# A change to a kernel

A Trainium2 kernel in raw Bass. Each change is traced through the code before it is run; then its result is given, and at the end why.

## The inputs

From the reference program:

~~~python
kernel_name = 'mk_flamingo_gated_d4_seqx_r8_903d22'
~~~

The reference program's inputs, by name, type and shape:

~~~text
x: float32 [32, 128, 128]
itok_S_0_31: int32 [128]
ctx_1024: float32 [32, 128, 128]
mask_1x1xSxS2_ik0: int32 [1, 1, 128, 128]
g_xattn: float32 [4]
g_ffn: float32 [4]
L0_ffn_phi_w: float32 [2048, 128]
L0_ffn_phi_b: float32 [2048]
L0_ffn_expert_w: float32 [64, 128, 128]
L0_ffn_expert_b: float32 [64, 128]
L1_xattn_Wq: float32 [128, 128]
L1_xattn_bq: float32 [128]
L1_xattn_Wk: float32 [128, 128]
L1_xattn_bk: float32 [128]
L1_xattn_Wv: float32 [128, 128]
L1_xattn_bv: float32 [128]
L1_xattn_Wo: float32 [128, 128]
L1_xattn_bo: float32 [128]
L1_ffn_centroids: float32 [16, 128]
L1_ffn_expert_biases: float32 [16]
L1_ffn_Wr: float32 [16, 128, 128]
L1_ffn_br: float32 [16, 128]
L1_ffn_Ws: float32 [2, 128, 128]
L1_ffn_bs: float32 [2, 128]
L2_ffn_gate_w: float32 [128, 8]
L2_ffn_w1: float32 [8, 128, 512]
L2_ffn_w2: float32 [8, 512, 128]
L3_xattn_Wq: float32 [128, 128]
L3_xattn_bq: float32 [128]
L3_xattn_Wk: float32 [128, 128]
L3_xattn_bk: float32 [128]
L3_xattn_Wv: float32 [128, 128]
L3_xattn_bv: float32 [128]
L3_xattn_Wo: float32 [128, 128]
L3_xattn_bo: float32 [128]
L3_ffn_gate_w: float32 [128, 8]
L3_ffn_gate_b: float32 [8]
L3_ffn_w1: float32 [8, 128, 512]
L3_ffn_b1: float32 [8, 512]
L3_ffn_w2: float32 [8, 512, 128]
L3_ffn_b2: float32 [8, 128]
~~~

## The kernel

This version passes the check below. Parts that the changes do not touch are left out, as marked.

~~~python
import numpy as np
from contextlib import ExitStack
import concourse.bass as bass
from concourse import mybir
F32 = mybir.dt.float32
F32R = mybir.dt.float32r
BF16 = mybir.dt.bfloat16
I32 = mybir.dt.int32
U32 = mybir.dt.uint32
ALU = mybir.AluOpType
ACT = mybir.ActivationFunctionType
AX = mybir.AxisListType
B, S, D = 32, 128, 128
GB = 4
NG = B // GB
GD = GB * D
EPS = 1e-5
NL, NP = 64, 32
NE_L0 = NL * NP
H, HD = 16, 8
NR = 16
# ... lines 22 to 29 left out
        self.eng, self.sem, self.base, self.k = eng, sem, 0, 0
# ... lines 31 to 57 left out
    def sb(self, name, shape, dt=F32):
        return self.ctx.enter_context(self.nc.sbuf_tensor(f"{self.name}_{name}", shape, dt))
    def bank(self, name, dt=F32):
        return self.ctx.enter_context(self.nc.psum_tensor(f"{self.name}_{name}", [128, 512], dt))
    def sem(self, name):
        self.sems.append(self.nc.alloc_semaphore(f"{self.name}_{name}"))
        return self.sems[-1]
    def block(self):
        return self.ctx.enter_context(self.nc.Block())
class Front:
    def __init__(self, st, p):
        self.st, self.p = st, p
        self.xn = [st.sb(f"xn{u}", [128, GB, D]) for u in range(2)]
        self.xnT = [st.sb(f"xnT{u}", [128, GD]) for u in range(2)]
        self.ps = st.bank("frontT")
        self.xn_ready = st.sem("xn_ready")
        self.xn_used = st.sem("xn_used")
        self.xnT_ps = st.sem("xnT_ps")
        self.xnT_ready = st.sem("xnT_ready")
        self.xnT_used = st.sem("xnT_used")
    def vector(self, eng, n, u, counted=True):
        nc, p = self.st.nc, self.p
        if counted:
            eng.wait_ge(self.xn_used, n + 1)
# ... lines 82 to 87 left out
    def tensor(self, eng, n, u):
        nc = self.st.nc
        eng.wait_ge(self.xn_ready, n + 1)
        eng.wait_ge(self.xnT_ready, n + 1)
        for j in range(GB):
            ins = nc.tensor.transpose(self.ps[:, j * D:(j + 1) * D], self.xn[u][:, j, :], self.p.ident[:])
        ins.then_inc(self.xnT_ps, 1)
    def scalar(self, eng, n, u, counted=True):
        nc = self.st.nc
        eng.wait_ge(self.xnT_ps, n + 1)
        if counted:
            eng.wait_ge(self.xnT_used, n + 1)
        nc.scalar.activation(self.xnT[u][:], self.ps[:], ACT.Copy).then_inc(self.xnT_ready, 1)
def stand(eng, waited):
    eng.sem_inc(waited, 1)
def credit(eng, *pairs):
    for sem, n in pairs:
        eng.sem_inc(sem, n)
class Tail:
    STEPS = 3
    def __init__(self, st, p):
        self.st, self.p = st, p
        self.stats = st.sb("bn", [128, GB, 6])
        self.mv = st.sb("mv", [128, 2, GB, 2])
        self.var_ready = st.sem("var_ready")
# ... lines 113 to 132 left out
    def hand_over(self, eng, n, u):
# ... lines 134 to 136 left out
        nc.vector.tensor_scalar(self.mv[:, u, :, 1], self.mv[:, u, :, 1], EPS, None, ALU.add)\
            .then_inc(self.var_ready, 1)
    def gpsimd(self, eng, n, u):
        nc, p = self.st.nc, self.p
        eng.wait_ge(self.var_ready, n + 2)
        nc.gpsimd.tensor_tensor(p.rstd[:, bass.ds(n * GB, GB)], self.mv[:, u, :, 1], p.mhalf[:, 0:GB], ALU.pow)\
            .then_inc(self.rstd_done, 1)
# ... lines 144 to 172 left out
def stage_a(nc, p, d):
    PB, RP = 16, 6
    NK, NQ4 = S // PB, S // 4
    with Stage(nc, "A") as st:
        xn = [st.sb(f"xn{u}", [128, GB, D]) for u in range(2)]
        xnT = st.sb("xnT", [128, S, B])
# ... lines 179 to 186 left out
        front = [st.bank(f"front{u}") for u in range(2)]
# ... lines 188 to 224 left out
        def _(g):
# ... lines 226 to 234 left out
            for n in range(NG):
                g.wait_ge(s["var_ready"], n + 1)
# ... lines 237 to 248 left out
        def _(v):
            steps = Steps(v, s["v_step"])
# ... lines 251 to 258 left out
            def hand_over(n, counted):
                cols = slice(n * GB, (n + 1) * GB)
# ... lines 261 to 295 left out
            added, known = {}, {}
# ... lines 297 to 309 left out
        def _(a):
            a.wait_ge(s["g_in"], 32)
            nc.scalar.activation(p.gate[:], graw[:], ACT.Tanh).then_inc(s["gate_ready"], 1)
            for n in range(NG):
                a.wait_ge(s["xT_ps"], n + 1)
                nc.scalar.activation(xnT[:, :, n * GB:(n + 1) * GB].rearrange("p s b -> p b s"),
                                     front[n % 2][:].rearrange("p (b s) -> p b s", b=GB), ACT.Copy).then_inc(s["xT_ready"], 1)
# ... lines 317 to 321 left out
        def _(t):
# ... lines 323 to 334 left out
            for h in range(S // 16):
# ... lines 336 to 338 left out
                for k in range(4 * h, 4 * h + 4):
                    if k >= RP:
                        t.wait_ge(s["y_out_a" if k % 2 else "y_out_v"], (k - RP) // 2 + 1)
# ... lines 342 to 346 left out
class FrontHalves:
    def __init__(self, st, p, one=False):
        self.st, self.p, self.at = st, p, int(one)
        self.xn = [st.sb(f"xn{u}", [128, GB, D]) for u in range(2)]
# ... lines 351 to 367 left out
    def tensor(self, eng, n, u, first):
        nc = self.st.nc
        eng.wait_ge(self.xn_ready, n + 1)
        if not first:
            eng.wait_ge(self.halves, n)
        for j in range(GB):
            ins = nc.tensor.transpose(self.ps[:, j * D:(j + 1) * D], self.xn[u][:, j, :], self.p.ident[:])
        ins.then_inc(self.xnT_ps, 1)
    def scalar(self, eng, n, u):
        eng.wait_ge(self.xnT_ps, n + 1)
        self.st.nc.scalar.activation(self.hi[u][:], self.ps[:], ACT.Copy).then_inc(self.hi_ready, 1)
# ... lines 379 to 382 left out
class SoftUnit:
    def __init__(self, st, size, probs_used, phiT, bias3, every, ring=4, delay=1, banks=2):
        self.st, self.size, self.ng, self.RING, self.delay = st, size, 512 // size, ring, delay
# ... lines 386 to 404 left out
    def bank(self, k):
        return self.banks[k % len(self.banks)]
    def grouped(self, k):
        return self.E[k % self.RING][:].rearrange("p (n q) -> p n q", q=self.size)
    def scalar_split(self, q):
        cols = slice(q * 512, (q + 1) * 512)
        self.st.nc.scalar.activation(self.hi[:, cols], self.raw[:, cols], ACT.Copy).then_inc(self.phi_hi, 1)
    def vector_split(self, eng, q):
        cols = slice(q * 512, (q + 1) * 512)
# ... lines 414 to 416 left out
    def tensor_logits(self, eng, k, x, p):
        q, bank, last = k % NQ, self.bank(k)[:], k - len(self.banks)
        nc, cols = self.st.nc, slice(q * 512, (q + 1) * 512)
# ... lines 420 to 425 left out
        xhi, xlo = x
        nc.tensor.matmul(bank, xhi, self.hi[:, cols], start=True, stop=False)
        nc.tensor.matmul(bank, xlo, self.hi[:, cols], start=False, stop=False)
        ins = nc.tensor.matmul(bank, xhi, self.lo[:, cols], start=False, stop=self.bias3 is None)
# ... lines 430 to 432 left out
    def vector(self, eng, k):
        nc, before = self.st.nc, k - self.delay
# ... lines 435 to 454 left out
    def scalar_exp(self, eng, k):
# ... lines 456 to 462 left out
        for g in range(self.ng):
            cols = slice(g * self.size, (g + 1) * self.size)
            ins = nc.scalar.activation(e[:, cols], self.bank(k)[:, cols], ACT.Exp, bias=self.m[:, k % 4, g:g + 1])
        ins.then_inc(self.exp_done, 1)
    def gpsimd(self, eng, k):
        e = self.grouped(k)
        eng.wait_ge(self.inverse_done, k + 1)
        self.st.nc.gpsimd.tensor_tensor(e, e, self.r[:, k % 2, :].unsqueeze(2)
                                        .to_broadcast([128, self.ng, self.size]), ALU.mult).then_inc(self.probs_ready, 1)
NQ = NE_L0 // 512
UG = GB * NQ
def stage_b1(nc, p, d, XtT):
    LAG, DELAY = 5, 2
    NU = NG * UG
    with Stage(nc, "B1") as st:
        front = FrontHalves(st, p)
        probs_used = st.sem("probs_used")
        soft = SoftUnit(st, NP, probs_used, p.phiT[0], p.bias3, 2, 8, DELAY, 3)
        acc = [st.bank(f"acc{q}") for q in range(NQ)]
# ... lines 482 to 532 left out
        def _(t):
# ... lines 534 to 538 left out
            def dispatch(k):
                t.wait_ge(soft.probs_ready, k + 3)
                nc.tensor.matmul(acc[k % NQ][:], front.xn[k // UG % 2][:, k % UG // NQ, :], soft.E[k % soft.RING][:],
                                 start=False, stop=False, skip_group_check=True).then_inc(probs_used, 1)
            for k in range(NU):
# ... lines 544 to 546 left out
                cols = slice(w // NQ * 128, (w // NQ + 1) * 128)
# ... lines 548 to 557 left out
def stage_mid(nc, p, d, XtT, yn):
    NC = NE_L0 // 128
    with Stage(nc, "M") as st:
        eb = st.sb("eb", [NL, 128])
# ... lines 562 to 567 left out
        ew_in, tr, v_step, var_ready, rs_ready = st.sem("ew_in"), st.sem("tr"), st.sem("v_step"), st.sem("var"), st.sem("rs")
# ... lines 569 to 573 left out
        def _(sp):
            sp.dma_start(eb[:], d["expert_b"]).then_inc(ew_in, 16)
# ... lines 576 to 579 left out
        def _(g):
            for u in range(2):
                half = slice(u * NC // 2, (u + 1) * NC // 2)
                g.wait_ge(var_ready, u + 1)
# ... lines 584 to 588 left out
            for q in range(4):
                cols = slice(q * 512, (q + 1) * 512)
                nc.gpsimd.tensor_tensor(p.phiT[1][:, cols], p.phiT[1][:, cols], bc[:, cols], ALU.subtract)
        @block.vector
        def _(v):
            steps = Steps(v, v_step)
            for u in range(2):
# ... lines 596 to 608 left out
                nc.vector.tensor_scalar(variance, variance, EPS, None, ALU.add).then_inc(var_ready, 1)
            for u in range(2):
                v.wait_ge(rs_ready, u + 1)
                for c in range(u * NC // 2, (u + 1) * NC // 2):
                    nc.vector.tensor_scalar(xtn[:, c, :], xt[:, c, :], mv[:, c, 0:1], rs[:, c:c + 1],
                                            ALU.subtract, ALU.mult).then_inc(norm, 1)
# ... lines 615 to 628 left out
        def _(t):
# ... lines 630 to 640 left out
            for q in range(4):
                t.wait_ge(back, q + 1)
                for c in range(4 * q, 4 * q + 4):
                    cols = slice((c % 4) * 128, (c % 4 + 1) * 128)
                    nc.tensor.matmul(ybanks[q][:, cols], sel[:, c * 128:(c + 1) * 128], eb[:], start=True, stop=False,
                                     skip_group_check=True)
# ... lines 647 to 651 left out
def stage_b2(nc, p, d, yn, Yt):
    LAG, DELAY = 4, 2
    NU = NG * UG
    with Stage(nc, "B2") as st:
        front, tail = FrontHalves(st, p, one=True), Tail(st, p)
# ... lines 657 to 661 left out
        v_step = st.sem("v_step")
# ... lines 663 to 724 left out
        def _(a):
# ... lines 726 to 730 left out
            def move(k):
                a.wait_ge(ct_ready, k + 1 + soft.RING)
                a.wait_ge(ct_used, k + 1)
                nc.scalar.activation(CT[k % 2][:], ct_ps[k % 2][:], ACT.Copy).then_inc(ct_moved, 1)
# ... lines 735 to 746 left out
        def _(t):
# ... lines 748 to 756 left out
            def combine(k):
                n, j, q = k // UG, k % UG // NQ, k % NQ
                if k % UG == 0 and n >= 2:
                    t.wait_ge(tail.var_ready, n)
# ... lines 761 to 765 left out
            for k in range(NU):
# ... lines 767 to 769 left out
                cols = slice(w // NQ * 128, (w // NQ + 1) * 128)
# ... lines 771 to 785 left out
class Route:
    R = B * S
# ... lines 788 to 792 left out
        self.st, self.p, nc = st, p, st.nc
# ... lines 794 to 825 left out
    def prepare(self, g):
# ... lines 827 to 835 left out
        nc.gpsimd.tensor_tensor(self.rw[:], self.rw[:], self.rw0[:], ALU.subtract).then_inc(self.const_done, 1)
# ... lines 837 to 872 left out
    def ranks(self, t, m, bank):
        nc, M = self.st.nc, self.M16[m % 2]
        t.wait_ge(self.M_ready, m + 1)
        nc.tensor.matmul(bank[:, 0:GB * NX], self.strict16[:], M[:].rearrange("p b e -> p (b e)"), start=True, stop=False,
                         skip_group_check=True)
        for j in range(GB):
            ins = nc.tensor.matmul(bank[:, (j + 1) * NX:(GB + 1) * NX].rearrange("p (b e) -> p b e", e=NX), self.ones16[:],
                                   M[:, j:j + 1, :].to_broadcast([128, GB - j, NX]), start=False, stop=(j == GB - 1),
                                   skip_group_check=True)
        return ins
    PICKS, PARTS = 13, 18
    def choose(self, m, i, bank):
        nc, u = self.st.nc, m % 2
        cols = slice(m * GB, (m + 1) * GB)
# ... lines 887 to 917 left out
def stage_attn(nc, p, d, name, gate, rope, first, route=None, keyed=False):
# ... lines 919 to 929 left out
    for use in (["x", "const"] if keyed else ["const"]) + FIRST:
        if (use, 0) not in turn_of:
# ... lines 932 to 944 left out
    for use, m in (("logits", NG - 2), ("out", NG - 1), ("ranks", NG - 2)):
        if route or use == "out":
            turn_of[use, m] = len(turn_of)
    with Stage(nc, name) as st:
        xn = [st.sb(f"xn{u}", [128, GB, D]) for u in range(2)]
        xnT = st.sb("xnT", [128, GD])
# ... lines 951 to 970 left out
        E = [st.sb(f"E{i}", [128, 512]) for i in range(4)]
        PT = [st.sb(f"PT{i}", [128, 512]) for i in range(4)]
        rinv = [st.sb(f"rinv{i}", [128, 128]) for i in range(2)]
        OT = [st.sb(f"OT{u}", [128, GD]) for u in range(2)]
        tail = Tail(st, p)
# ... lines 976 to 1006 left out
        def _(sp):
# ... lines 1008 to 1013 left out
            sp.dma_start(W_all[:], d[f"{name}_W"]).then_inc(s["w_in"], 16)
            sp.dma_start(bias_all[:], d[f"{name}_b"]).then_inc(s["w_in"], 16)
            if rope:
                sp.dma_start(tab_all[:], d["rope"]).then_inc(s["w_in"], 16)
            sp.dma_start(bo[:], d[f"{name}_bo"].to_broadcast([128, 128])).then_inc(s["w_in"], 16)
            sp.dma_start(mi[:], d[f"{name}_mask"]).then_inc(s["w_in"], 16)
            sp.wait_ge(s["w_in"], 16 * NW)
# ... lines 1021 to 1032 left out
            def put_keys(n):
                u = n % 2
                sp.wait_ge(s["k_split"], n + 1)
                for i, part in enumerate((hi["k"], lo["k"])):
                    sp.dma_start(split_d["k"][u][i], part[:].bitcast(F32)).then_inc(s["k_put"], 16)
# ... lines 1038 to 1052 left out
            for n in range(NG):
                if n < 2:
                    sp.wait_ge(s["zeroed"], n + 1)
# ... lines 1056 to 1068 left out
        def _(g):
            def zero(u):
                if first:
                    nc.gpsimd.memset(p.KS[u][:].bitcast(F32), 0.0).then_inc(s["zeroed"], 1)
                else:
                    g.sem_inc(s["zeroed"], 1)
# ... lines 1075 to 1093 left out
            g.wait_ge(s["zeroed"], 2)
            zero_rest(1)
            g.wait_ge(s["QS_zeroed"], 2)
            def fold(e):
# ... lines 1098 to 1100 left out
                nc.gpsimd.tensor_tensor(wf[:], wr[:], wb[:], ALU.subtract).then_inc(s["w_diff"], 1)
# ... lines 1102 to 1125 left out
        def _(v):
            steps = Steps(v, s["v_step"])
# ... lines 1128 to 1135 left out
            if keyed:
                v.sem_inc(s["k_sum"], 1)
                v.wait_ge(s["aux_full"], 1)
                nc.vector.tensor_copy(xnT[:], aux[0][:]).then_inc(free(0), 1)
            v.wait_ge(s["w_in"], 16 * NW)
# ... lines 1141 to 1143 left out
            def take(use, n):
# ... lines 1145 to 1147 left out
                if use == "x":
                    nc.vector.tensor_copy(xnT[:], bank[:]).then_inc(free(a), 1)
# ... lines 1150 to 1185 left out
            def divide(b):
                n, cols = b // GB, slice((b % GB) * 128, (b % GB + 1) * 128)
# ... lines 1188 to 1243 left out
            for n in range(NG):
                for w in range(UG):
# ... lines 1246 to 1273 left out
                    if n and route and w == NORMALISE:
                        v.wait_ge(tail.rstd_done, n + 2)
                        v.wait_ge(tail.var_ready, n + 1)
# ... lines 1277 to 1290 left out
        def _(a):
            def upper(k, n):
                a.wait_ge(s[k + "_sum"], n + 1)
                if n:
                    a.wait_ge(s[k + "_put"], n * 32)
                nc.scalar.activation(hi[k][:], t1[k][:], ACT.Copy).then_inc(s[k + "_hi"], 1)
# ... lines 1297 to 1305 left out
            def move(k):
# ... lines 1307 to 1309 left out
                nc.scalar.activation(PT[k % 4][:], pt[k % 2][:], ACT.Copy).then_inc(s["pt_moved"], 1)
# ... lines 1311 to 1315 left out
            def put_q(n):
# ... lines 1317 to 1319 left out
                for i, part in enumerate((hi["q"], lo["q"])):
                    a.dma_start(split_d["q"][n % 2][i], part[:].bitcast(F32)).then_inc(s["q_put"], 16)
            def move_rows(m):
# ... lines 1323 to 1326 left out
                nc.scalar.activation(xrT[:], aux[t % 2][:], ACT.Copy).then_inc(free(t), 1)
# ... lines 1328 to 1348 left out
        def _(t):
            def put(use, n):
# ... lines 1351 to 1355 left out
                if use == "x":
                    for j in range(GB):
                        ins = nc.tensor.transpose(bank[:, j * 128:(j + 1) * 128], xn[u][:, j, :], p.ident[:])
                elif use == "v":
# ... lines 1360 to 1362 left out
                else:
# ... lines 1364 to 1368 left out
                    ins = nc.tensor.matmul(bank[:], W[f"W{use}T"][:], (xnT if use[0] == "q" else cT[u])[:],
# ... lines 1370 to 1379 left out
            def put_route(use, m):
# ... lines 1381 to 1392 left out
                elif use == "logits":
# ... lines 1394 to 1413 left out
            def attend(k):
# ... lines 1415 to 1421 left out
                for at, weights in ((0, VZ[n % 2][:, j, :]), (128, OZ[:])):
                    for c in range(NHG):
                        ins = nc.tensor.matmul(pp[b % 2][c * HW:(c + 1) * HW, at:at + 128],
                                               weights[:, hg * 128 + c * HW:hg * 128 + (c + 1) * HW],
                                               PT[k % 4][:, c * 128:(c + 1) * 128], start=(hg == 0 and at == 0),
                                               stop=(hg == NHG - 1), skip_group_check=True)
# ... lines 1428 to 1430 left out
            t.wait_ge(s["w_in"], 16 * NW)
# ... lines 1432 to 1475 left out
class Router:
    STEPS = 9
    def __init__(self, st, p, name, ne, over_chosen):
        self.st, self.p, self.name, self.ne, self.over_chosen = st, p, name, ne, over_chosen
# ... lines 1480 to 1485 left out
        self.G = [st.sb(f"G{u}", [128, GB, ne]) for u in range(2)]
        self.GT = [st.sb(f"GT{u}", [128, 128]) for u in range(2)]
# ... lines 1488 to 1491 left out
        self.G_ready, self.GT_ps, self.GT_ready, self.G_used = s("G_ready"), s("GT_ps"), s("GT_ready"), s("G_used")
# ... lines 1493 to 1500 left out
    def tensor(self, eng, n, xT):
        nc = self.st.nc
        eng.wait_ge(self.GT_ready, n + 1)
        for j in range(GB):
            ins = nc.tensor.matmul(self.ps[:, j * self.ne:(j + 1) * self.ne], xT[:, j * 128:(j + 1) * 128], self.W[:],
                                   start=True, stop=True)
        ins.then_inc(self.logits, 1)
# ... lines 1508 to 1510 left out
    def choose(self, eng, n, steps):
# ... lines 1512 to 1520 left out
        nc.vector.tensor_tensor(self.E[:], L, self.top[:, :, 0:1].to_broadcast([128, GB, ne]), ALU.subtract)\
# ... lines 1522 to 1524 left out
        for j in range(GB):
            ins = nc.vector.match_replace(out=self.mr[:, j, :], in_to_replace=self.rv[:, j, :],
                                          in_values=self.L[:, j, :], imm_value=TAKEN)
        steps.link(ins)
    def weigh(self, eng, n, u, steps):
        nc, ne = self.st.nc, self.ne
        eng.wait_ge(self.exp, n + 1)
        if not self.over_chosen:
            steps.link(nc.vector.tensor_reduce(self.r[:], self.E[:], AX.X, ALU.add))
        steps.link(nc.vector.scalar_tensor_tensor(self.E[:], self.mr[:, :, 0:ne], TAKEN, self.E[:],
                                                  ALU.is_equal, ALU.mult))
        if self.over_chosen:
            steps.link(nc.vector.tensor_reduce(self.r[:], self.E[:], AX.X, ALU.add))
        steps.link(nc.vector.reciprocal(self.r[:], self.r[:]))
        nc.vector.tensor_tensor(self.G[u][:], self.E[:], self.r[:].unsqueeze(2).to_broadcast([128, GB, ne]), ALU.mult)\
            .then_inc(self.G_ready, 1)
        eng.wait_ge(self.G_ready, n + 1)
    VSTEPS = 7
    def scalar_exp(self, eng, n):
        eng.wait_ge(self.diff, n + 1)
        self.st.nc.scalar.activation(self.E[:], self.E[:], ACT.Exp).then_inc(self.exp, 1)
    def tensor_turn(self, eng, n, u):
        eng.wait_ge(self.G_ready, n + 1)
        stand(eng, self.turn_waited)
        self.st.nc.tensor.transpose(self.ps[0:GB * self.ne, 128:256], self.G[u][:].rearrange("p a e -> p (a e)"),
                                    self.p.ident[:]).then_inc(self.GT_ps, 1)
    def scalar_turn(self, eng, n, u):
        eng.wait_ge(self.GT_ps, n + 1)
# ... lines 1553 to 1575 stand in the diff
            sp.dma_start(bs[64:65, :, :], d["L1F_bs"]).then_inc(s["w_in"], 16)
            rt.load(sp, d)
            sp.dma_start(WrT[:], d["L1F_WrT"]).then_inc(s["w_in"], 16)
            sp.wait_ge(s["zeroed"], 1)
            for j in range(GB):
                sp.dma_start(blk[j * NR:(j + 1) * NR, j * D:(j + 1) * D], d["L1F_br"]).then_inc(s["blk_in"], 16)
            route.fill(sp, d)
        @block.gpsimd
# ... lines 1584 to 1605 stand in the diff
            nc.vector.memset(rt.GT[1][64:65, :], 1.0)
            v.wait_ge(s["w_in"], 48)
            v.wait_ge(s["zeroed"], 1)
            steps.link(nc.vector.tensor_tensor(Ws[:, 0, :], Ws[:, 0, :], Ws[:, 1, :], ALU.add))
            steps.link(nc.vector.tensor_scalar(Ws[:, 0, :], Ws[:, 0, :], 0.5, None, ALU.mult))
            steps.link(nc.vector.tensor_tensor(bs[64:65, 0, :], bs[64:65, 0, :], bs[64:65, 1, :], ALU.add))
# ... lines 1612 to 1679 stand in the diff
            rt.tensor(t, 0, front.xnT[0])
# ... lines 1681 to 1714 stand in the diff
def stage_l2_attn(nc, p, d, xf, L):
    SCALE = float(np.sqrt(D // 16))
    with Stage(nc, "A2") as st:
        tail = Tail(st, p)
        cT, cN = st.sb("cT", [128, B, S]), st.sb("cN", [128, B, D])
        negm, sums = st.sb("negm", [128, 2, GB]), st.sb("sums", [128, 4, GB])
        xn, xnT, E, PT = ([st.sb(f"{k}{u}", [128, GD]) for u in range(2)] for k in ("xn", "xnT", "E", "PT"))
        W, rot = st.sb("W", [128, NX]), [st.sb(f"rot{u}", [128, GD]) for u in range(2)]
        front, routed = st.bank("front"), st.bank("routed")
        sc, pt, po = ([st.bank(f"{k}{u}") for u in range(2)] for k in ("sc", "pt", "po"))
        s = {k: st.sem(k) for k in ("cT_in0", "cT_in1", "cN_in0", "cN_in1", "v_step", "xn_ready", "xnT_ps", "xnT_ready",
                                    "sc_ready", "max_ready", "exp_done", "pt_ready", "pt_moved", "po_ready", "x_new",
                                    "W_in", "xf_last", "xf_ready", "xfT_ps", "rot_ready", "logits", "L_ready")}
        block = st.block()
        FIRST = 2 * GB
        TURN, PICK = 6, 7
        def normalise(ops, out, n):
            for j in range(GB):
                b = n * GB + j
                ins = ops.tensor_scalar(out(j), p.X[:, b, :], p.mean[:, b:b + 1], p.rstd[:, b:b + 1],
                                        ALU.subtract, ALU.mult)
            return ins
        def xn_of(n):
            return lambda j: xn[n % 2][:, j * D:(j + 1) * D]
        @block.sync
        def _(sp):
            sp.dma_start(cT[:, 0:FIRST, :], d["ctxT"][:, 0:FIRST, :]).then_inc(s["cT_in0"], 16)
            sp.dma_start(cN[:, 0:FIRST, :], d["ctx"][:, 0:FIRST, :]).then_inc(s["cN_in0"], 16)
# ... lines 1743 to 1746 left out
        def _(g):
            credit(g, (tail.rstd_done, 2))
# ... lines 1749 to 1755 left out
        def _(v):
            steps = Steps(v, s["v_step"])
            credit(v, (tail.var_ready, 1))
# ... lines 1759 to 1797 left out
            v.wait_ge(tail.var_ready, NG + 1)
            normalise(nc.vector, lambda j: xf[:, (NG - 1) * GB + j, :], NG - 1).then_inc(s["xf_last"], 1)
        @block.scalar
        def _(a):
            for t in range(NG + PICK):
                if t < NG:
# ... lines 1804 to 1806 left out
                    nc.scalar.activation(xnT[t % 2][:], front[:], ACT.Copy).then_inc(s["xnT_ready"], 1)
                if 0 <= t - 2 < NG:
# ... lines 1809 to 1812 left out
                    nc.scalar.activation(PT[n % 2][:], pt[n % 2][:], ACT.Copy).then_inc(s["pt_moved"], 1)
                if 0 <= t - PICK < NG:
                    n = t - PICK
                    a.wait_ge(s["logits"], n + 1)
                    nc.scalar.activation(L[:, n * GB:(n + 1) * GB, :],
                                         routed[:, 0:GB * NX].rearrange("p (b e) -> p b e", e=NX), ACT.Copy)\
                        .then_inc(s["L_ready"], 1)
                if 0 <= t - 1 < NG:
# ... lines 1821 to 1824 left out
                    for j in range(GB):
                        nc.scalar.activation(E[n % 2][:, j * 128:(j + 1) * 128], sc[n % 2][:, j * 128:(j + 1) * 128], ACT.Exp,
                                             bias=negm[:, n % 2, j:j + 1], scale=SCALE,
                                             accum_out=sums[:, n % 4, j:j + 1]).then_inc(s["exp_done"], 1)
                if 0 <= t - TURN < NG:
                    n = t - TURN
                    a.wait_ge(s["xfT_ps"], n + 1)
                    nc.scalar.activation(rot[n % 2][:], routed[:], ACT.Copy).then_inc(s["rot_ready"], 1)
        @block.tensor
        def _(t_):
            for t in range(NG + PICK):
                n0, n1, n2, n3, turned, picked = t, t - 1, t - 2, t - 3, t - TURN, t - PICK
                if n0 < NG:
                    t_.wait_ge(s["xn_ready"], n0 + 1)
                    if n0:
                        t_.wait_ge(s["xnT_ready"], n0)
                    for j in range(GB):
                        ins = nc.tensor.transpose(front[:, j * 128:(j + 1) * 128], xn[n0 % 2][:, j * 128:(j + 1) * 128],
# ... lines 1843 to 1852 left out
                if 0 <= n1 < NG:
                    t_.wait_ge(s["xnT_ready"], n1 + 1)
# ... lines 1855 to 1857 left out
                    for j in range(GB):
                        ins = nc.tensor.matmul(sc[n1 % 2][:, j * 128:(j + 1) * 128], xnT[n1 % 2][:, j * 128:(j + 1) * 128],
# ... lines 1860 to 1887 left out
def stage_l2_ffn(nc, p, d, gate, route, xn, L, key):
    NP2 = B // 2
    SL = NX * CAP
# ... lines 1891 to 1895 left out
    with Stage(nc, "F2") as st:
        tail = Tail(st, p)
        rot = [st.sb(f"rot{i}", [128, GD]) for i in range(2)]
        xg = st.sb("xg", [128, B, SL])
        w1, w2 = st.sb("w1", [128, NX, FF]), st.sb("w2", [128, NX, FC, 128])
        hT = [st.sb(f"hT{i}", [128, GD]) for i in range(2 * FC)]
# ... lines 1902 to 1904 left out
        iota, upper = st.sb("iota", [128, 2 * SL]), st.sb("upper", [128, 128])
        m = st.sb("m", [128, B])
        G, chosen, slot = st.sb("G", [128, B * NX]), st.sb("chosen", [128, B * NX]), st.sb("slot", [128, B * NX])
        work = [st.sb(f"work{i}", [128, S]) for i in range(RW)]
        PT = [st.sb(f"PT{i}", [128, S]) for i in range(RW)]
# ... lines 1910 to 1912 left out
        khi = st.sb("khi", [128, GD], F32R)
        k_d = nc.dram_tensor("F2_ksplit", (2, 128, GD), F32, kind="Internal").ap()
# ... lines 1915 to 1918 left out
        s = {k: st.sem(k) for k in (
            "w_in", "c_in", "v_step", "diff", "exp", "probs", "probs_T",
# ... lines 1921 to 1925 left out
        def _(sp):
# ... lines 1927 to 1931 left out
            sp.dma_start(w1[:], d["F2_w1"]).then_inc(s["w_in"], 16)
            sp.dma_start(w2[:], d["F2_w2"]).then_inc(s["w_in"], 16)
            sp.wait_ge(s["k_split"], 1)
            for i, part in enumerate((khi[:].bitcast(F32), rot[0][:])):
                sp.dma_start(k_d[i], part).then_inc(s["k_put"], 16)
# ... lines 1937 to 1943 left out
        def _(g):
            credit(g, (tail.rstd_done, 2))
            g.wait_ge(s["k_hi"], 1)
            nc.gpsimd.tensor_tensor(rot[0][:].bitcast(F32R), rot[0][:], khi[:].bitcast(F32), ALU.subtract).then_inc(s["k_split"], 1)
# ... lines 1948 to 1957 left out
        def _(v):
            steps = Steps(v, s["v_step"])
# ... lines 1960 to 1987 left out
            nc.vector.tensor_copy(G[:], yb[1][:, B * NX:2 * B * NX]).then_inc(s["G_ready"], 1)
# ... lines 1989 to 2029 left out
        def _(a):
# ... lines 2031 to 2035 left out
            nc.scalar.activation(khi[:], rot[0][:], ACT.Copy).then_inc(s["k_hi"], 1)
# ... lines 2037 to 2040 left out
            def take_turned(i):
# ... lines 2042 to 2046 left out
                nc.scalar.activation(WT[i % 2][:], gb[0][:], ACT.Copy).then_inc(s["WT_ready"], 1)
                a.wait_ge(s["y_turned"], i + 1)
                nc.scalar.activation(rot[i % 2][:], gb[1][:], ACT.Copy).then_inc(s["yT_ready"], 1)
# ... lines 2050 to 2063 left out
        def _(t):
# ... lines 2065 to 2078 left out
            nc.tensor.matmul(ob[1][:, 0:B * NX], upper[:], chosen[:], start=True, stop=True).then_inc(s["ranked"], 1)
# ... lines 2080 to 2087 left out
            def first(q, c):
# ... lines 2089 to 2121 left out
            def put_back(i):
# ... lines 2123 to 2125 left out
                for j in range(2):
                    for c in range(2):
                        cols = slice((2 * j + c) * 128, (2 * j + c + 1) * 128)
# ... lines 2129 to 2133 left out
            t.wait_ge(s["w_in"], 32)
# ... lines 2135 to 2147 left out
def stage_l3_ffn(nc, p, d, name, gate, out, route):
# ... lines 2149 to 2152 left out
    with Stage(nc, name) as st:
# ... lines 2154 to 2157 left out
        blk = st.sb("blk", [GB * NX, GD])
# ... lines 2159 to 2164 left out
        both = st.sb("both", [128, TOPK, B, NX])
        G = st.sb("G", [128, B, NX])
        GT = st.sb("GT", [GB * NX, NG, 128])
# ... lines 2168 to 2192 left out
        def _(sp):
            sp.dma_start(consts[:], d[name + "_consts"]).then_inc(s["c_in"], 16)
            sp.wait_ge(route.w1_put, 16 * NX)
            sp.dma_start(w1[:], route.w1_d.rearrange("e p f -> p e f")).then_inc(s["w_in"], 16)
            sp.wait_ge(s["zeroed"], 1)
            for j in range(GB):
                sp.dma_start(blk[j * NX:(j + 1) * NX, j * D:(j + 1) * D], d[name + "_b2"]).then_inc(s["blk_in"], 16)
# ... lines 2200 to 2224 left out
        def _(g):
            nc.gpsimd.memset(blk[:], 0.0).then_inc(s["zeroed"], 1)
# ... lines 2227 to 2238 left out
        def _(v):
            steps = Steps(v, s["v_step"])
# ... lines 2241 to 2254 left out
            nc.vector.tensor_tensor(dif[:], mx[:, 1, :], mx[:, 0, :], ALU.subtract).then_inc(s["diff"], 1)
# ... lines 2256 to 2292 left out
            nc.vector.tensor_tensor(G[:], both[:, 0, :, :], both[:, 1, :, :], ALU.add).then_inc(s["G_ready"], 1)
# ... lines 2294 to 2300 left out
            def initial(n):
                v.wait_ge(s["init_ps"], n + 1)
                xn = xgroup(p, n)
# ... lines 2304 to 2319 left out
            v.wait_ge(s["w_in"], 16)
# ... lines 2321 to 2330 left out
            def total(n):
                v.wait_ge(s["part_sum"], n + 1)
                v.wait_ge(s["scaled"], n + 1)
                cols = slice(n * GB, (n + 1) * GB)
                nc.vector.tensor_tensor(xgroup(p, n), yl[0][:, cols, :], yl[1][:, cols, :], ALU.add).then_inc(s["x_new"], 1)
# ... lines 2336 to 2347 left out
        def _(a):
            a.dma_start(w2[:], d[name + "_w2"].rearrange("p e c o -> p e (c o)")).then_inc(s["w2_in"], 16)
            for m in LAST:
                a.wait_ge(s["rows_ps"], m - LAST[0] + 1)
                nc.scalar.activation(xT[m % 2][:], hb[m % 2][:], ACT.Copy).then_inc(s["xT_done"], 1)
# ... lines 2353 to 2355 left out
            for u in range(2):
                nc.scalar.activation(GT[:, u * GB:(u + 1) * GB, :], hb[u][0:GB * NX, :].rearrange("p (n t) -> p n t", t=128),
                                     ACT.Copy).then_inc(s["GT_ready"], 1)
# ... lines 2359 to 2363 left out
            def leave(i):
# ... lines 2365 to 2367 left out
                nc.scalar.activation(ys[i % RY][:], yb[i % 2][:, 0:D], ACT.Copy).then_inc(s["y_out"], 1)
# ... lines 2369 to 2373 left out
            for n in range(NG):
                a.wait_ge(yl_in[n], 32)
                for j in range(GB):
                    b = n * GB + j
                    ins = nc.scalar.activation(yl[1][:, b, :], yl[1][:, b, :], ACT.Copy,
                                               scale=gsc[:, 1, b:b + 1])
                ins.then_inc(s["scaled"], 1)
        @block.tensor
        def _(t):
# ... lines 2383 to 2395 left out
            t.wait_ge(s["GT_ready"], 2)
            t.wait_ge(s["blk_in"], 64)
# ... lines 2398 to 2402 left out
            def first(i):
# ... lines 2404 to 2420 left out
            def initial(n):
                if n:
                    t.wait_ge(s["init_used"], n)
                nc.tensor.matmul(initb[:], GT[:, n, :], blk[:], start=True, stop=True).then_inc(s["init_ps"], 1)
# ... lines 2425 to 2459 left out
        def sb(name, shape, dt=F32, at=ctx):
            return at.enter_context(nc.sbuf_tensor(name, shape, dt))
# ... lines 2462 to 2571 left out
~~~

## The check

Each version is built for the chip and then run in the instruction-level simulator with its race detector on. The run must end, and the outputs must be finite and agree with the reference within bounds. A version can fail by a data race, a semaphore race, a deadlock, NaN or inf, wrong values, a read of memory that it has not written, or a refusal by the build. The simulator fills memory that was never written with NaN and refuses most reads of bytes that still belong to an earlier tile.

## Change 1, to the kernel above

~~~diff
--- before.py
+++ after.py
@@ -1553,23 +1553,38 @@
         k = GB * self.ne
         self.st.nc.scalar.activation(self.GT[u][0:k, :], self.ps[0:k, 128:256], ACT.Copy).then_inc(self.GT_ready, 1)
 def stage_l1_ffn(nc, p, d, route):
-    NO, NA, RP, SH = NR // 4, NR - NR // 4, 6, 3
+    NQ, RP, RB = NR // 4, 6, 4
+    NA = NQ - 1
+    GIVEN, OWN, ADDS = NA * GB, 4 * GB, 2 * GB + 2
     with Stage(nc, "F1") as st:
         front, tail = Front(st, p), Tail(st, p)
         rt = Router(st, p, "L1F", NR, False)
         WrT = st.sb("WrT", [128, NR, 128])
+        Whi = st.sb("Whi", [128, NR, 128], F32R)
+        Wlo = st.sb("Wlo", [128, NR, 128], F32R)
+        xhi = [st.sb(f"xhi{u}", [128, GD], F32R) for u in range(2)]
+        xlo = [st.sb(f"xlo{u}", [128, GD], F32R) for u in range(2)]
         Ws = st.sb("Ws", [128, 2, 128])
         blk = st.sb("blk", [GB * NR + 1, GD])
         bs = st.sb("bs", [65, 2, 128])
         acc = [st.sb(f"acc{u}", [128, GB, D]) for u in range(2)]
         given = [st.sb(f"given{u}", [128, GD]) for u in range(2)]
         part = [st.sb(f"part{i}", [128, GD]) for i in range(RP)]
-        db = [st.bank(f"ownb{i}") for i in range(2)]
-        ab = [st.bank(f"givenb{i}") for i in range(3)]
+        lanes = st.sb("lanes", [128, GB, GD])
+        ab = [st.bank(f"givenb{i}") for i in range(RB)]
+        db = st.bank("ownb")
         sh = st.bank("shared")
-        s = {k: st.sem(k) for k in ("w_in", "blk_in", "zeroed", "v_step", "ws_ready", "e_ready", "own_used", "given_used",
-                                    "given_added", "given_taken")}
+        s = {k: st.sem(k) for k in ("w_in", "blk_in", "zeroed", "v_step", "ws_ready", "w_hi", "w_lo", "x_hi", "x_lo",
+                                    "given_ready", "own_ready", "sh_ready", "sh_added", "own_used", "given_used", "given_added",
+                                    "given_taken")}
         block = st.block()
+        def lower(v, n, u):
+            v.wait_ge(s["x_hi"], n + 1)
+            nc.vector.tensor_tensor(xlo[u][:], front.xnT[u][:], xhi[u][:].bitcast(F32), ALU.subtract)\
+                .then_inc(s["x_lo"], 1)
+        def upper(a, n, u):
+            a.wait_ge(front.xnT_ready, n + 2)
+            nc.scalar.activation(xhi[u][:], front.xnT[u][:], ACT.Copy).then_inc(s["x_hi"], 1)
         @block.sync
         def _(sp):
             sp.dma_start(Ws[:], d["L1F_WsT"]).then_inc(s["w_in"], 16)
@@ -1584,22 +1599,36 @@
         def _(g):
             nc.gpsimd.memset(blk[:], 0.0).then_inc(s["zeroed"], 1)
             credit(g, (tail.rstd_done, 2))
-            credit(g, (s["given_added"], RP))
+            credit(g, (s["given_added"], ADDS))
+            for i in range(NQ):
+                g.wait_ge(s["w_hi"], i + 1)
+                nc.gpsimd.tensor_tensor(Wlo[:, 4 * i:4 * i + 4, :], WrT[:, 4 * i:4 * i + 4, :],
+                                        Whi[:, 4 * i:4 * i + 4, :].bitcast(F32), ALU.subtract).then_inc(s["w_lo"], 1)
             def group(n, u, first, more):
+                for j in range(GB):
+                    g.wait_ge(s["given_used"], n * GIVEN + NA * j + 2 + RB)
+                    g.wait_ge(s["given_added"], n * ADDS + 2 * j + ADDS)
+                    nc.gpsimd.tensor_tensor(lanes[:, j, :], part[NA * j % RP][:], part[(NA * j + 1) % RP][:], ALU.add)\
+                        .then_inc(s["given_added"], 1)
+                    g.wait_ge(s["given_used"], n * GIVEN + NA * j + 3 + RB)
+                    g.wait_ge(s["given_added"], n * ADDS + 2 * j + 1 + ADDS)
+                    nc.gpsimd.tensor_tensor(lanes[:, j, :], lanes[:, j, :], part[(NA * j + 2) % RP][:], ALU.add)\
+                        .then_inc(s["given_added"], 1)
+                    if j == 2 and not first:
+                        tail.gpsimd(g, n - 1, 1 - u)
+                g.wait_ge(s["given_added"], n * ADDS + 2 * GB + ADDS)
+                nc.gpsimd.tensor_tensor(lanes[:, :, 0:256], lanes[:, :, 0:256], lanes[:, :, 256:512], ALU.add)\
+                    .then_inc(s["given_added"], 1)
                 g.wait_ge(s["given_taken"], n + 1)
-                for m in range(1, NA):
-                    g.wait_ge(s["given_used"], n * NA + m + 4)
-                    g.wait_ge(s["given_added"], n * (NA - 1) + m - 1 + RP)
-                    nc.gpsimd.tensor_tensor(given[u][:], part[0][:] if m == 1 else given[u][:], part[m % RP][:], ALU.add)\
-                        .then_inc(s["given_added"], 1)
-                    if m == 8 and not first:
-                        tail.gpsimd(g, n - 1, 1 - u)
+                g.wait_ge(s["given_added"], n * ADDS + 2 * GB + 1 + ADDS)
+                nc.gpsimd.tensor_tensor(given[u][:].rearrange("p (a o) -> p a o", a=GB), lanes[:, :, 0:128],
+                                        lanes[:, :, 128:256], ALU.add).then_inc(s["given_added"], 1)
             over_groups_skewed(g, group)
             tail.gpsimd(g, NG - 1, 1)
         @block.vector
         def _(v):
             steps = Steps(v, s["v_step"])
-            credit(v, (tail.var_ready, 1), (s["own_used"], 3), (s["given_taken"], 2))
+            credit(v, (tail.var_ready, 1), (s["own_used"], 4), (s["sh_added"], 1), (s["given_taken"], 2))
             front.vector(v, 0, 0)
             rt.start(v, steps)
             nc.vector.memset(rt.GT[0][64:65, :], 1.0)
@@ -1612,68 +1641,80 @@
             steps.link(nc.vector.tensor_scalar(blk[64:65, :].rearrange("p (a o) -> p a o", a=GB),
                                                bs[64:65, 0:1, :].to_broadcast([1, GB, D]), 0.5, None, ALU.mult))
             v.sem_inc(s["ws_ready"], 1)
+            lower(v, 0, 0)
             rt.vector(v, 0, 0, steps)
             def finish(n, u):
                 xg = xgroup(p, n)
-                v.wait_ge(s["given_added"], (n + 1) * (NA - 1) + RP)
+                v.wait_ge(s["given_added"], (n + 2) * ADDS)
+                v.wait_ge(s["sh_added"], n + 2)
                 nc.vector.tensor_tensor(acc[u][:], acc[u][:], given[u][:].rearrange("p (a o) -> p a o", a=GB), ALU.add)\
                     .then_inc(s["given_taken"], 1)
                 v.wait_ge(s["given_taken"], n + 3)
                 tail.vector(v, n, u, steps, nc.vector.scalar_tensor_tensor(xg, acc[u][:], p.gate[:, 5:6], xg,
                                                                            ALU.mult, ALU.add))
-            def own(n, u, k, i):
-                v.wait_ge(s["e_ready"], k + 4 * i + 5)
-                v.wait_ge(s["own_used"], n * (NO + 1) + i + 4)
-                for j in range(GB):
-                    ins = nc.vector.scalar_tensor_tensor(acc[u][:, j, :], db[i % 2][:, j * 128:(j + 1) * 128],
-                                                         rt.G[u][:, j, 4 * i + 3:4 * i + 4], acc[u][:, j, :],
-                                                         ALU.mult, ALU.add)
-                ins.then_inc(s["own_used"], 1)
+            def own(n, u, j):
+                v.wait_ge(s["own_ready"], n * GB + j + 1)
+                for e in range(4):
+                    if e:
+                        v.wait_ge(s["own_used"], n * OWN + 4 * j + e + 4)
+                    before = acc[u][:, j, :] if e else front.xn[u][:, j, :]
+                    nc.vector.scalar_tensor_tensor(acc[u][:, j, :], db[:, e * 128:(e + 1) * 128],
+                                                   rt.G[u][:, j, NA * 4 + e:NA * 4 + e + 1], before,
+                                                   ALU.mult, ALU.add).then_inc(s["own_used"], 1)
+            def add_shared(n, u):
+                v.wait_ge(s["sh_ready"], n + 1)
+                v.wait_ge(s["own_used"], n * OWN + OWN + 4)
+                nc.vector.tensor_tensor(acc[u][:], sh[:].rearrange("p (a o) -> p a o", a=GB), acc[u][:], ALU.add)\
+                    .then_inc(s["sh_added"], 1)
             def group(n, u, first, more):
-                k = n * (NR + 1)
                 if more:
                     front.vector(v, n + 1, 1 - u)
-                v.wait_ge(s["e_ready"], k + SH + 1)
-                nc.vector.tensor_tensor(acc[u][:], sh[:].rearrange("p (a o) -> p a o", a=GB), front.xn[u][:], ALU.add)\
-                    .then_inc(s["own_used"], 1)
-                own(n, u, k, 0)
+                own(n, u, 0)
                 if not first:
                     finish(n - 1, 1 - u)
-                own(n, u, k, 1)
+                own(n, u, 1)
                 if more:
+                    lower(v, n + 1, 1 - u)
                     rt.choose(v, n + 1, steps)
-                own(n, u, k, 2)
+                own(n, u, 2)
                 if more:
                     rt.weigh(v, n + 1, 1 - u, steps)
-                own(n, u, k, 3)
+                own(n, u, 3)
+                add_shared(n, u)
             over_groups_skewed(v, group, steps, 2 * (rt.VSTEPS + tail.STEPS))
-            v.wait_ge(s["own_used"], NG * (NO + 1) + 3)
             finish(NG - 1, 1)
         @block.scalar
         def _(a):
             credit(a, (front.xnT_ready, 1), (rt.GT_ready, 1))
             front.scalar(a, 0, 0)
+            upper(a, 0, 0)
+            a.wait_ge(s["w_in"], 48)
+            for i in range(NQ):
+                nc.scalar.activation(Whi[:, 4 * i:4 * i + 4, :], WrT[:, 4 * i:4 * i + 4, :], ACT.Copy)\
+                    .then_inc(s["w_hi"], 1)
             rt.scalar_exp(a, 0)
             def group(n, u, more):
                 a.wait_ge(rt.G_ready, n + 1)
-                for m in range(NA):
-                    if m == 1:
+                for j in range(GB):
+                    a.wait_ge(s["given_added"], n * ADDS + 2 * j + (8 if j >= 2 else 6))
+                    for q in range(NA):
+                        k = NA * j + q
+                        a.wait_ge(s["given_ready"], n * GIVEN + k + 1)
+                        for c in range(4):
+                            ins = nc.scalar.activation(part[k % RP][:, c * D:(c + 1) * D], ab[k % RB][:, c * D:(c + 1) * D],
+                                                       ACT.Copy, scale=rt.G[u][:, j, 4 * q + c:4 * q + c + 1])
+                        ins.then_inc(s["given_used"], 1)
+                    if j == 0:
                         rt.scalar_turn(a, n, u)
-                    e = m // 3 * 4 + m % 3
-                    a.wait_ge(s["e_ready"], n * (NR + 1) + e + (1 if e < SH else 2))
-                    a.wait_ge(s["given_added"], n * (NA - 1) + (m + 1 if m < RP else max(m - RP, 1) + RP))
-                    for j in range(GB):
-                        ins = nc.scalar.activation(part[m % RP][:, j * D:(j + 1) * D], ab[m % 3][:, j * D:(j + 1) * D],
-                                                   ACT.Copy, scale=rt.G[u][:, j, e:e + 1])
-                    ins.then_inc(s["given_used"], 1)
-                    if m == 4 and more:
-                        front.scalar(a, n + 1, 1 - u)
-                    if m == 9 and more:
+                        if more:
+                            front.scalar(a, n + 1, 1 - u)
+                            upper(a, n + 1, 1 - u)
+                    if j == 2 and more:
                         rt.scalar_exp(a, n + 1)
             over_groups(a, group)
         @block.tensor
         def _(t):
-            credit(t, (front.xn_used, 2), (front.xnT_used, 2), (s["given_used"], 3))
+            credit(t, (front.xn_used, 2), (front.xnT_used, 2), (s["given_used"], RB))
             front.tensor(t, 0, 0)
             t.wait_ge(rt.in_, 32)
             t.wait_ge(front.xnT_ready, 2)
@@ -1681,34 +1722,45 @@
             t.wait_ge(s["w_in"], 48)
             t.wait_ge(s["blk_in"], 64)
             t.wait_ge(s["ws_ready"], 1)
+            t.wait_ge(s["w_lo"], NQ)
+            def product(u, q, j, bank):
+                cols = slice(j * 128, (j + 1) * 128)
+                hi_w = Whi[:, 4 * q:4 * q + 4, :].rearrange("p e o -> p (e o)")
+                lo_w = Wlo[:, 4 * q:4 * q + 4, :].rearrange("p e o -> p (e o)")
+                nc.tensor.matmul(bank[:], xlo[u][:, cols], hi_w, start=True, stop=False)
+                nc.tensor.matmul(bank[:], xhi[u][:, cols], lo_w, start=False, stop=False)
+                return nc.tensor.matmul(bank[:], xhi[u][:, cols], hi_w, start=False, stop=True)
+            def given_of(n, u, j, q):
+                k = NA * j + q
+                t.wait_ge(s["given_used"], n * GIVEN + k + 1)
+                product(u, q, j, ab[k % RB]).then_inc(s["given_ready"], 1)
+            def own_of(n, u, j):
+                t.wait_ge(s["own_used"], n * OWN + 4 * j + 4)
+                product(u, NA, j, db).then_inc(s["own_ready"], 1)
+            def shared(n, u):
+                t.wait_ge(rt.GT_ready, n + 2)
+                t.wait_ge(s["sh_added"], n + 1)
+                for j in range(GB):
+                    nc.tensor.matmul(sh[:, j * 128:(j + 1) * 128], front.xnT[u][:, j * 128:(j + 1) * 128], Ws[:, 0, :],
+                                     start=(j == 0), stop=False, skip_group_check=True)
+                nc.tensor.matmul(sh[:], rt.GT[u][0:65, :], blk[:], start=False, stop=True, skip_group_check=True)\
+                    .then_inc(s["sh_ready"], 1)
             def group(n, u, more):
-                k = n * (NR + 1)
-                for e in range(NR):
-                    if e == SH:
-                        rt.tensor_turn(t, n, u)
-                        t.wait_ge(rt.GT_ready, n + 2)
-                        t.wait_ge(s["own_used"], n * (NO + 1) + 1)
-                        for j in range(GB):
-                            nc.tensor.matmul(sh[:, j * 128:(j + 1) * 128], front.xnT[u][:, j * 128:(j + 1) * 128], Ws[:, 0, :],
-                                             start=(j == 0), stop=False, skip_group_check=True)
-                        nc.tensor.matmul(sh[:], rt.GT[u][0:65, :], blk[:], start=False, stop=True, skip_group_check=True)\
-                            .then_inc(s["e_ready"], 1)
-                    i, m = e // 4, e // 4 * 3 + e % 4
-                    if e % 4 < 3:
-                        t.wait_ge(s["given_used"], n * NA + m + 1)
-                    else:
-                        t.wait_ge(s["own_used"], n * (NO + 1) + i + 3)
-                    bank = ab[m % 3] if e % 4 < 3 else db[i % 2]
-                    for j in range(GB):
-                        ins = nc.tensor.matmul(bank[:, j * 128:(j + 1) * 128],
-                                               front.xnT[u][:, j * 128:(j + 1) * 128], WrT[:, e, :], start=True, stop=True)
-                    ins.then_inc(s["e_ready"], 1)
-                    if e == 4 and more:
+                t.wait_ge(s["x_lo"], n + 1)
+                rt.tensor_turn(t, n, u)
+                for j in range(GB):
+                    given_of(n, u, j, 0)
+                    given_of(n, u, j, 1)
+                    own_of(n, u, j)
+                    given_of(n, u, j, 2)
+                    if j == 0 and more:
                         front.tensor(t, n + 1, 1 - u)
-                    if e == 8 and more:
+                    if j == 1 and more:
                         t.wait_ge(front.xnT_ready, n + 3)
                         rt.tensor(t, n + 1, front.xnT[1 - u])
-                t.wait_ge(s["e_ready"], k + NR + 1)
+                    if j == 2:
+                        shared(n, u)
+                t.wait_ge(s["given_ready"], n * GIVEN + GIVEN)
                 t.sem_inc(front.xnT_used, 1)
                 t.sem_inc(front.xn_used, 1)
             over_groups(t, group)
~~~

### Trace

1. Hunks, all in `stage_l1_ffn` (NR=16, GB=4, NG=8):
- Constants: NQ=4, RP=6, RB=4, NA=3, GIVEN=12, OWN=16, ADDS=10. New F32R buffers `Whi`, `Wlo`, `xhi`, `xlo`, and `lanes`; banks become 4 `ab`, 1 `db`, `sh`; new semaphores; helpers `lower`, `upper`.
- GpSimd: `given_added` credit 10, `Wlo` split, sums into `lanes`, folds into `given[u]`.
- Vector credits: `own_used` 4, `sh_added` 1.
- Vector: `lower`, new `own`, `add_shared`, `finish` waits; the final `own_used` wait is dropped.
- Scalar: `upper`, `Whi` copy, scaled copies `ab` to `part`; `given_used` credit 4.
- Tensor: `product`, `given_of`, `own_of`, `shared`.

2. PSUM: `front.ps`, `rt.ps`, 4+1+1 gives 8 banks, as before (2+2+3+1). Each `product` output is 512 columns, one bank. SBUF grows by 8+8+4+4+8 = 32 KiB per partition; the persistent total cannot be formed because lines 2462 onward are left out. F32R writes by Scalar (`khi`) and GpSimd (`rot[0][:].bitcast(F32R)`) are printed elsewhere. A Vector write into an F32R tile is not printed, and the Trainium skill does not say it is refused.

3. Values. Expert e=4q+c lands in `ab` column block c, scaled by `G[:, j, 4q+c]`. `lanes[:, j]` sums q=0..2; folding 512→256→128 sums c. `own` covers experts 12..15, seeded from `xn`. `add_shared` adds `sh`. All 16 experts, the shared part and `xn` are counted once. `w_hi` and `w_lo` (≥4 before the first product) cover the weights.

4. `ab` ring. Tensor waits `given_used >= 12n+k+1`. With credit 4, that is Scalar's read of unit 12n+k−4, the same bank since 12%4=0. Scalar waits `given_ready >= 12n+k+1`. Both directions hold.

5. `part` ring. GpSimd's first add waits `12n+3j+6`: 3j+2 units are done, covering parts 3j and 3j+1. The second waits 3j+3 units. Scalar at j overwrites the parts of j−2. For j=2 it waits `10n+12`, two adds of group n, which finishes j=0; j=3 waits 10n+14. For j=0 it waits 10n+6, meaning 6 adds of group n−1 (j=2 done); j=1 waits 10n+8, j=3 done. The ring is closed. GpSimd's self-waits `10n+2j+10` chain every add behind the previous one, and the folds wait 10n+18 and 10n+19. `finish` waits (n+2)·10, the last fold of group n. `given_taken >= n+1` with credit 2 means finish(n−2), the last reader of `given[u]`.

6. `db` and `acc`. `own_of` waits `16n+4j+4`: all four reads of the previous j are done. `own` e≥1 waits for step e−1. `add_shared` waits 16n+20, all 16 steps. `shared(n)` waits `sh_added >= n+1`, add_shared(n−1). Does `own(n,0)` overwrite `acc[u]` under finish(n−2)'s read? That finish ran in group n−1 ahead of `tail.vector` steps and later self-waits on Vector, so the order is carried. Does `own` read `G[u]` after its write? `weigh` ends with `eng.wait_ge(self.G_ready, n + 1)`.

7. `xn[u]` is now read by Vector in `own(n,j)`, e=0, up to j=3. `front.vector(n+2)` rewrites it at the start of group n+1 on the same engine. Between them stand the waits for e=1..3 and `own_used >= 16n+20`, which complete the read.

8. `xhi`/`xlo`. `upper(n+1)` writes `xhi[1-u]` in Scalar group n after j=0. Its last readers are Tensor's products of group n−1 and `lower(n−1)`. Scalar has seen `given_ready >= 12n+3`, and matmuls complete in program order per the Trainium skill, "PSUM — Partial Sum Buffer"; Tensor had also waited on `x_lo`. `lower(n+1)` follows `own_ready` of group n. `xnT[u]` is rewritten after `xnT_used`, which Tensor raises after `x_lo >= n+1` and `given_ready >= 12n+12`, the latter issued after `shared(n)`. These are ordered.

9. `rt.ps` is one bank: logits in columns 0:64, the transposed G in 128:256. Tensor writes the logits of n+1 after `GT_ready >= n+2`, so scalar_turn(n) is finished. `tensor_turn(n)` follows `G_ready`, after Vector's `choose`. No two engines meet there in the printed lines.

10. `G[u]` reuse. `weigh(n+1)` writes `G[1-u]` in Vector group n; Scalar read it in group n−1. `weigh` waits `exp >= n+2`, from `scalar_exp(n+1)` in Scalar group n, later in a FIFO queue. `GT[u]` written by scalar_turn(n) against shared(n−2): Scalar saw `given_ready` of group n. Closed.

11. Deadlock, group 0. Tensor: `x_lo>=1` needs `lower(0)`, after `ws_ready`, needing `upper(0)`; met. j=0 units, then `front.tensor(1)` needs `xn_ready>=2` (Vector group start) and `xnT_ready>=2`. Scalar after j=0: scalar_turn, `front.scalar(1)`, `upper(1)`. Tensor j=1: `own_of` waits own(0,0); then `rt.tensor(1)` needs `xnT_ready>=3`, `GT_ready>=2`, both met. Tensor j=2 `own_of` needs own(1) only. Vector: `lower(1)`, `choose(1)` needs logits, then own(2), then `weigh` needs `exp`, issued by Scalar after j=2, which needs unit 8, after own_of(2). Tensor own_of(3) needs own(2), which precedes `weigh`. No cycle.

12. Middle group n. Vector `finish(n−1)` needs GpSimd's folds of n−1, which need Scalar group n−1 only. `front.vector(n+1)` needs `rstd` of incoming data; lines 82 to 87 are left out. `tail.gpsimd(n−1)` after j=2 waits `var_ready >= n+1`, from `finish(n−1)`, which sits after own(n,0) and is reachable. `tail.vector` is left out; a wait on `rstd_done` there is offset by credit 2. Scalar j=2 needs GpSimd j=0 of group n, behind the fold of n−1 waiting finish(n−3). Last group: Tensor `shared(7)` waits add_shared(6); the final `finish(7,1)` waits `sh_added >= 9` and `given_added >= 90`, equal to 10+80. All reachable.

13. Semaphore races: is any wait met by two incrementers? Credits come from the incrementing engine for `given_added`, `own_used`, `sh_added`. `given_used` gets credit 4 from Tensor and increments from Scalar; Scalar's first increment follows `given_ready>=1`, which follows the credit in Tensor's stream. GpSimd's waits start at 6, above the credit. Scalar's waits `given_added >= 6, 8` in group 0 are met by the single credit of 10, and GpSimd's first add waits 10 behind it. `ADDS` waits 6 and 8 lie inside one jump, so only one increment meets them. Step counts passed to `over_groups_skewed` are unchanged, and `lower` adds no step. If those loops are dynamic, the indices `k % RP`, `k % RB` stay static.

14. Weighing: no certain fault shows. The split drops only xlo·Wlo, a small term. The riskiest new access is Scalar's overwrite of `part` under GpSimd's adds, closed by `given_added >= n*ADDS + 2*j + (8 if j >= 2 else 6)`. Next is the `G` rewrite in step 10, which rests on Scalar's queue order; then SBUF space. A pass is expected.

Verdict before the run: it passes the check (chance of passing: 77 in 100).

### Result

The version passed the check. It also gave the right result on a Trainium2 chip.

## Why change 1 passed

A near version failed with a data race:

~~~text
PsumBankConflict: PSUM bank conflict (core 0): Activation READ(F1_e0) and the earlier DVE READ(F1_e0) both use PSUM bank 2, partitions 0-31, and nothing orders them: the earlier instruction is DVE instruction #1756 and engine Activation is only synchronized with DVE instructions through #1751.
[cut]
~~~

From that version to this one (the hunks that bear on the fault; 6 others are left out):

~~~diff
--- before.py
+++ after.py
@@ -1554,6 +1554,7 @@
         self.st.nc.scalar.activation(self.GT[u][0:k, :], self.ps[0:k, 128:256], ACT.Copy).then_inc(self.GT_ready, 1)
 def stage_l1_ffn(nc, p, d, route):
-    NQ, NA = NR // 4, NR - NR // 4
-    PQ, RP = NQ * GB, 6
+    NQ, RP, RB = NR // 4, 6, 4
+    NA = NQ - 1
+    GIVEN, OWN, ADDS = NA * GB, 4 * GB, 2 * GB + 2
     with Stage(nc, "F1") as st:
         front, tail = Front(st, p), Tail(st, p)
@@ -1570,8 +1571,10 @@
         given = [st.sb(f"given{u}", [128, GD]) for u in range(2)]
         part = [st.sb(f"part{i}", [128, GD]) for i in range(RP)]
-        eb = [st.bank(f"e{j}") for j in range(GB)]
+        lanes = st.sb("lanes", [128, GB, GD])
+        ab = [st.bank(f"givenb{i}") for i in range(RB)]
+        db = st.bank("ownb")
         sh = st.bank("shared")
         s = {k: st.sem(k) for k in ("w_in", "blk_in", "zeroed", "v_step", "ws_ready", "w_hi", "w_lo", "x_hi", "x_lo",
-                                    "e_ready", "sh_ready", "sh_added", "own_used", "given_used", "given_added",
+                                    "given_ready", "own_ready", "sh_ready", "sh_added", "own_used", "given_used", "given_added",
                                     "given_taken")}
         block = st.block()
@@ -1640,17 +1653,16 @@
                 tail.vector(v, n, u, steps, nc.vector.scalar_tensor_tensor(xg, acc[u][:], p.gate[:, 5:6], xg,
                                                                            ALU.mult, ALU.add))
-            def own(n, u, i):
-                if i == 1:
-                    v.wait_ge(s["sh_added"], n + 2)
-                elif i:
-                    v.wait_ge(s["own_used"], n * PQ + 4 * i + 4)
-                for j in range(GB):
-                    v.wait_ge(s["e_ready"], n * PQ + 4 * i + j + 1)
-                    before = acc[u][:, j, :] if i else front.xn[u][:, j, :]
-                    nc.vector.scalar_tensor_tensor(acc[u][:, j, :], eb[j][:, 384:512], rt.G[u][:, j, 4 * i + 3:4 * i + 4],
-                                                   before, ALU.mult, ALU.add).then_inc(s["own_used"], 1)
+            def own(n, u, j):
+                v.wait_ge(s["own_ready"], n * GB + j + 1)
+                for e in range(4):
+                    if e:
+                        v.wait_ge(s["own_used"], n * OWN + 4 * j + e + 4)
+                    before = acc[u][:, j, :] if e else front.xn[u][:, j, :]
+                    nc.vector.scalar_tensor_tensor(acc[u][:, j, :], db[:, e * 128:(e + 1) * 128],
+                                                   rt.G[u][:, j, NA * 4 + e:NA * 4 + e + 1], before,
+                                                   ALU.mult, ALU.add).then_inc(s["own_used"], 1)
             def add_shared(n, u):
                 v.wait_ge(s["sh_ready"], n + 1)
-                v.wait_ge(s["own_used"], n * PQ + 8)
+                v.wait_ge(s["own_used"], n * OWN + OWN + 4)
                 nc.vector.tensor_tensor(acc[u][:], sh[:].rearrange("p (a o) -> p a o", a=GB), acc[u][:], ALU.add)\
                     .then_inc(s["sh_added"], 1)
@@ -1684,25 +1696,24 @@
             def group(n, u, more):
                 a.wait_ge(rt.G_ready, n + 1)
-                for i in range(NQ):
-                    added = (n + 1) * (NA - 1) + 3 * (i - 2) + 2 if i >= 2 else n * (NA - 1) + 3 * (i + 2) + 2
-                    a.wait_ge(s["given_added"], added)
-                    for j in range(GB):
-                        a.wait_ge(s["e_ready"], n * PQ + 4 * i + j + 1)
-                        for c in range(3):
-                            ins = nc.scalar.activation(part[(3 * i + c) % RP][:, j * D:(j + 1) * D],
-                                                       eb[j][:, c * D:(c + 1) * D], ACT.Copy,
-                                                       scale=rt.G[u][:, j, 4 * i + c:4 * i + c + 1])
+                for j in range(GB):
+                    a.wait_ge(s["given_added"], n * ADDS + 2 * j + (8 if j >= 2 else 6))
+                    for q in range(NA):
+                        k = NA * j + q
+                        a.wait_ge(s["given_ready"], n * GIVEN + k + 1)
+                        for c in range(4):
+                            ins = nc.scalar.activation(part[k % RP][:, c * D:(c + 1) * D], ab[k % RB][:, c * D:(c + 1) * D],
+                                                       ACT.Copy, scale=rt.G[u][:, j, 4 * q + c:4 * q + c + 1])
                         ins.then_inc(s["given_used"], 1)
-                        if i == 0 and j == 3:
-                            rt.scalar_turn(a, n, u)
-                        if i == 1 and j == 2 and more:
+                    if j == 0:
+                        rt.scalar_turn(a, n, u)
+                        if more:
                             front.scalar(a, n + 1, 1 - u)
                             upper(a, n + 1, 1 - u)
-                    if i == 2 and more:
+                    if j == 2 and more:
                         rt.scalar_exp(a, n + 1)
             over_groups(a, group)
         @block.tensor
         def _(t):
-            credit(t, (front.xn_used, 2), (front.xnT_used, 2), (s["given_used"], 4))
+            credit(t, (front.xn_used, 2), (front.xnT_used, 2), (s["given_used"], RB))
             front.tensor(t, 0, 0)
             t.wait_ge(rt.in_, 32)
@@ -1713,13 +1724,18 @@
             t.wait_ge(s["ws_ready"], 1)
             t.wait_ge(s["w_lo"], NQ)
-            def product(n, u, i, j):
-                t.wait_ge(s["given_used"], n * PQ + 4 * i + j + 1)
-                t.wait_ge(s["own_used"], n * PQ + 4 * i + j + 1)
+            def product(u, q, j, bank):
                 cols = slice(j * 128, (j + 1) * 128)
-                hi_w = Whi[:, 4 * i:4 * i + 4, :].rearrange("p e o -> p (e o)")
-                lo_w = Wlo[:, 4 * i:4 * i + 4, :].rearrange("p e o -> p (e o)")
-                nc.tensor.matmul(eb[j][:], xlo[u][:, cols], hi_w, start=True, stop=False)
-                nc.tensor.matmul(eb[j][:], xhi[u][:, cols], lo_w, start=False, stop=False)
-                nc.tensor.matmul(eb[j][:], xhi[u][:, cols], hi_w, start=False, stop=True).then_inc(s["e_ready"], 1)
+                hi_w = Whi[:, 4 * q:4 * q + 4, :].rearrange("p e o -> p (e o)")
+                lo_w = Wlo[:, 4 * q:4 * q + 4, :].rearrange("p e o -> p (e o)")
+                nc.tensor.matmul(bank[:], xlo[u][:, cols], hi_w, start=True, stop=False)
+                nc.tensor.matmul(bank[:], xhi[u][:, cols], lo_w, start=False, stop=False)
+                return nc.tensor.matmul(bank[:], xhi[u][:, cols], hi_w, start=False, stop=True)
+            def given_of(n, u, j, q):
+                k = NA * j + q
+                t.wait_ge(s["given_used"], n * GIVEN + k + 1)
+                product(u, q, j, ab[k % RB]).then_inc(s["given_ready"], 1)
+            def own_of(n, u, j):
+                t.wait_ge(s["own_used"], n * OWN + 4 * j + 4)
+                product(u, NA, j, db).then_inc(s["own_ready"], 1)
             def shared(n, u):
                 t.wait_ge(rt.GT_ready, n + 2)
~~~

A product against four experts fills a whole bank, so the main risk was two engines draining the same bank. The near version did that. Scalar read `eb[j][:, c * D:(c + 1) * D]` for c=0..2, columns 0:384, and Vector read `eb[j][:, 384:512]`. Both were released by the same `e_ready` count, and no printed wait orders the two reads of one product. The message names an Activation READ and a DVE READ of `F1_e0`, bank 2, partitions 0-31; that tensor is `eb[0]`, which these two lines read.

The rule comes from the Trainium skill, "PSUM — Partial Sum Buffer": two engines on one bank and quadrant collide, even when both read and the columns are disjoint. The message agrees. The near version on a chip: not run.

This version gives each product bank one reading engine. Experts 0..11 go to `ab[k % RB]`, read by Scalar alone. Experts 12..15 go to `db = st.bank("ownb")` through `product(u, NA, j, db)`, read by Vector alone. The kernel before the change was protected the same way, with separate `ab` and `db`.

That leaves Tensor against each reader. `given_used >= n * GIVEN + k + 1` with credit 4 covers unit k−4 in the same bank. `own_used >= n * OWN + 4 * j + 4` covers all earlier reads of `db`. `given_ready` and `own_ready` cover the other direction.

The trace in hindsight. The forecast was right. Steps 4 and 6 decided it by closing `ab` and `db` against Tensor. They never stated that each product bank has one reading engine, which is what the near version lacked, and step 14 ranked the `part` ring as the top risk instead. Step 1 lists the `given_used` credit under Scalar, but the diff puts it in Tensor's stream, as step 13 says. Step 12's "Scalar group n−1 only" passes over the `given_taken` wait before the last fold and the `tail.gpsimd` call inside the group; both can be reached, so its conclusion stands.

The result settles both doubts of step 2: the extra 32 KiB fit, and Vector's write into the F32R `xlo` was built and ran correctly on the chip. Step 6 leaned on the left-out `tail.vector`, step 9 on the left-out reads in `choose`, and step 12 guessed at the `rstd_done` wait.

To carry over. When a change packs several results into one PSUM bank, list every engine that reads that bank. Scalar and Vector reads of disjoint columns in the same bank and quadrant still need separate banks or quadrants, or an order between them, such as a wait.
